# A change to a kernel

A Trainium2 kernel in raw Bass. Each change is traced through the code before it is run; then its result is given, and at the end why.

## The inputs

From the reference program:

~~~python
kernel_name = 'mk_dlrm_tower_d1_rec_r8_85b26d'
~~~

The reference program's inputs, by name, type and shape:

~~~text
dense_ctx: float32 [2048, 16]
ids: int32 [2048, 32]
tbl_0: float32 [1250, 256]
tbl_1: float32 [1250, 256]
tbl_2: float32 [12500, 256]
tbl_3: float32 [12500, 256]
tbl_4: float32 [1000, 256]
tbl_5: float32 [1250, 256]
tbl_6: float32 [12500, 256]
tbl_7: float32 [1000, 256]
tbl_8: float32 [1000, 256]
tbl_9: float32 [12500, 256]
tbl_10: float32 [1250, 256]
tbl_11: float32 [1250, 256]
tbl_12: float32 [1250, 256]
tbl_13: float32 [1000, 256]
tbl_14: float32 [1250, 256]
tbl_15: float32 [1250, 256]
tbl_16: float32 [1000, 256]
tbl_17: float32 [1250, 256]
tbl_18: float32 [1000, 256]
tbl_19: float32 [1250, 256]
tbl_20: float32 [1250, 256]
tbl_21: float32 [12500, 256]
tbl_22: float32 [1250, 256]
tbl_23: float32 [12500, 256]
tbl_24: float32 [1250, 256]
tbl_25: float32 [12500, 256]
tbl_26: float32 [1250, 256]
tbl_27: float32 [12500, 256]
tbl_28: float32 [1250, 256]
tbl_29: float32 [1000, 256]
tbl_30: float32 [1000, 256]
tbl_31: float32 [1000, 256]
W_top1: float32 [512, 512]
b_top1: float32 [512]
W_top2: float32 [512, 256]
b_top2: float32 [256]
W_top3: float32 [256, 1]
~~~

## The kernel

This version passes the check below.

~~~python
from contextlib import ExitStack
import concourse.bass as bass
from concourse import mybir
F32 = mybir.dt.float32
U32 = mybir.dt.uint32
ALU = mybir.AluOpType
ACT = mybir.ActivationFunctionType
P = 128
N_FIELDS = 32
QUAD = P // N_FIELDS
def dlrm_tower(nc, index_t, base_t, dense_t, table, w1_t, b1_t, w2, b2_t, w3_t, out):
    NQ = index_t.shape[1]
    D = table.shape[1]
    ND = dense_t.shape[1]
    H1, H2 = w2.shape
    HALVES = D // P
    UQ, FQ, TQ = 2, 8, P // QUAD
    UNITS, TILES = NQ // UQ, NQ // TQ
    UPF, FPT = FQ // UQ, TQ // FQ
    UPT = UPF * FPT
    M1C, M2C = H1 // P, H2 // P
    KC = N_FIELDS // QUAD
    ROWS, COLS = 16, 6
    EARLY = 16
    assert HALVES == 2 and ND <= N_FIELDS and UNITS % ROWS == 0
    with ExitStack() as ctx:
        def sb(name, shape, dt=F32):
            return ctx.enter_context(nc.sbuf_tensor(name, shape, dt))
        def pb(name, shape):
            return ctx.enter_context(nc.psum_tensor(name, shape, F32))
        def sem(name):
            return ctx.enter_context(nc.semaphore(name))
        raw = sb("raw", [P, NQ], U32)
        base = sb("base", [P, 1], U32)
        index = sb("index", [P, NQ], U32)
        rows = [sb(f"rows{r}", [P, UQ, D]) for r in range(ROWS)]
        cols = [sb(f"cols{r}", [P, HALVES, UQ, P]) for r in range(COLS)]
        pairs = [sb(f"pairs{p}", [P, KC, P]) for p in range(2)]
        hidden1 = sb("hidden1", [P, M1C, P])
        hidden2 = sb("hidden2", [P, M2C, P])
        score = sb("score", [1, TILES, P])
        w1_sb = sb("w1_sb", [P, KC, H1])
        w2_sb = sb("w2_sb", [P, M1C, H2])
        w3_sb = sb("w3_sb", [P, M2C])
        b1_sb = sb("b1_sb", [P, M1C])
        b2_sb = sb("b2_sb", [P, M2C])
        identity = sb("identity", [P, P])
        ps_turn = [pb(f"ps_turn{k}", [P, HALVES, UQ, P]) for k in range(2)]
        ps_gram = [pb(f"ps_gram{k}", [P, FQ, P]) for k in range(2)]
        ps_l1 = pb("ps_l1", [P, M1C, P])
        ps_l23 = pb("ps_l23", [P, 512])
        index_loaded = [sem(f"index_loaded{i}") for i in range(2)]
        index_ready = sem("index_ready")
        gathered = [sem(f"gathered{r}") for r in range(ROWS)]
        transposed, cols_ready = sem("transposed"), sem("cols_ready")
        gram_done, pairs_ready = sem("gram_done"), sem("pairs_ready")
        pairs_zeroed = sem("pairs_zeroed")
        dense_loaded = [sem(f"dense_loaded{p}") for p in range(2)]
        identity_zeroed, identity_ready = sem("identity_zeroed"), sem("identity_ready")
        w1_loaded, w_loaded = sem("w1_loaded"), sem("w_loaded")
        l1_done, hidden1_ready = sem("l1_done"), sem("hidden1_ready")
        l2_done, hidden2_ready = sem("l2_done"), sem("hidden2_ready")
        l3_done, score_ready = sem("l3_done"), sem("score_ready")
        stored = sem("stored")
        block = ctx.enter_context(nc.Block())
        @block.sync
        def _(sp):
            sp.dma_start(base[:, :], base_t).then_inc(index_loaded[0], 16)
            sp.dma_start(raw[:, 0:EARLY], index_t[:, 0:EARLY]).then_inc(index_loaded[0], 16)
            sp.dma_start(raw[:, EARLY:NQ], index_t[:, EARLY:NQ]).then_inc(index_loaded[1], 16)
            def load_dense(n):
                sp.dma_start(pairs[n % 2][0:ND, 0, :], dense_t[n]).then_inc(dense_loaded[n % 2], 16)
            sp.wait_ge(pairs_zeroed, 2)
            load_dense(0)
            load_dense(1)
            sp.dma_start(b1_sb[:, :], b1_t).then_inc(w_loaded, 16)
            sp.dma_start(b2_sb[:, :], b2_t).then_inc(w_loaded, 16)
            sp.dma_start(w3_sb[:, :], w3_t).then_inc(w_loaded, 16)
            sp.dma_start(w1_sb[:, :, :], w1_t).then_inc(w1_loaded, 16)
            sp.dma_start(w2_sb[:, :, :], w2.rearrange("(m p) n -> p m n", p=P)).then_inc(w_loaded, 16)
            for n in range(TILES):
                if n + 2 < TILES:
                    sp.wait_ge(l1_done, n + 1)
                    load_dense(n + 2)
                sp.wait_ge(score_ready, n + 1)
                sp.dma_start(out[n:n + 1, :], score[:, n, :]).then_inc(stored, 16)
            sp.wait_ge(stored, 16 * TILES)
        @block.gpsimd
        def _(pool):
            pool.memset(identity[:, :], 0.0).then_inc(identity_zeroed, 1)
            pool.wait_ge(identity_zeroed, 1)
            pool.affine_select(out=identity[:, :], in_=identity[:, :], compare_op=ALU.not_equal, fill=1.0,
                               base=0, pattern=[[-1, P]], channel_multiplier=1).then_inc(identity_ready, 1)
            pool.wait_ge(index_ready, 1)
            for u in range(UNITS):
                if UQ * u == EARLY:
                    pool.wait_ge(index_ready, 2)
                if u >= ROWS:
                    pool.wait_ge(transposed, u - ROWS + 1)
                for k in range(UQ):
                    q = UQ * u + k
                    pool.indirect_dma_start(
                        out=rows[u % ROWS][:, k, :], out_offset=None, in_=table,
                        in_offset=bass.IndirectOffsetOnAxis(ap=index[:, q:q + 1], axis=0),
                    ).then_inc(gathered[u % ROWS], 16)
        @block.tensor
        def _(pe):
            def transposes(u):
                pe.wait_ge(gathered[u % ROWS], 16 * UQ * (u // ROWS + 1))
                if u >= 2:
                    pe.wait_ge(cols_ready, u - 1)
                for h in range(HALVES):
                    for k in range(UQ):
                        last = pe.transpose(ps_turn[u % 2][:, h, k, :],
                                            rows[u % ROWS][:, k, h * P:(h + 1) * P], identity[:, :])
                last.then_inc(transposed, 1)
            def gram(u):
                f = u // UPF
                pe.wait_ge(cols_ready, u + 1)
                if u % UPF == 0 and f >= 2:
                    pe.wait_ge(pairs_ready, f - 1)
                for k in range(UQ):
                    for h in range(HALVES):
                        x = cols[u % COLS][:, h, k, :]
                        last = pe.matmul(ps_gram[f % 2][:, UQ * (u % UPF) + k, :], x, x,
                                         start=(h == 0), stop=(h == HALVES - 1))
                last.then_inc(gram_done, 1)
            def layer1(n):
                pe.wait_ge(pairs_ready, FPT * (n + 1))
                pe.wait_ge(dense_loaded[n % 2], 16 * (n // 2 + 1))
                if n == 0:
                    pe.wait_ge(w1_loaded, 16)
                else:
                    pe.wait_ge(hidden1_ready, n)
                for m in range(M1C):
                    for c in range(KC):
                        last = pe.matmul(ps_l1[:, m, :], w1_sb[:, c, m * P:(m + 1) * P], pairs[n % 2][:, c, :],
                                         start=(c == 0), stop=(c == KC - 1))
                last.then_inc(l1_done, 1)
            def layer2(n):
                pe.wait_ge(hidden1_ready, n + 1)
                if n == 0:
                    pe.wait_ge(w_loaded, 64)
                else:
                    pe.wait_ge(score_ready, n)
                for m in range(M2C):
                    for c in range(M1C):
                        last = pe.matmul(ps_l23[:, m * P:(m + 1) * P], w2_sb[:, c, m * P:(m + 1) * P],
                                         hidden1[:, c, :], start=(c == 0), stop=(c == M1C - 1))
                last.then_inc(l2_done, 1)
            def layer3(n):
                pe.wait_ge(hidden2_ready, n + 1)
                for m in range(M2C):
                    last = pe.matmul(ps_l23[0:1, H2:H2 + P], w3_sb[:, m:m + 1], hidden2[:, m, :],
                                     start=(m == 0), stop=(m == M2C - 1))
                last.then_inc(l3_done, 1)
            pe.wait_ge(identity_ready, 1)
            for u in range(UNITS):
                transposes(u)
                if u >= 1:
                    gram(u - 1)
                n, at = u // UPT - 1, u % UPT
                if n >= 0:
                    if at == 2:
                        layer1(n)
                    if at == 4:
                        layer2(n)
                    if at == 6:
                        layer3(n)
            gram(UNITS - 1)
            layer1(TILES - 1)
            layer2(TILES - 1)
            layer3(TILES - 1)
        @block.scalar
        def _(act):
            def evacuate(u):
                act.wait_ge(transposed, u + 1)
                if u >= COLS:
                    act.wait_ge(gram_done, u - COLS + 1)
                act.copy(cols[u % COLS][:, :, :, :], ps_turn[u % 2][:, :, :, :]).then_inc(cols_ready, 1)
            def relu1(n):
                act.wait_ge(l1_done, n + 1)
                if n == 0:
                    act.wait_ge(w_loaded, 64)
                else:
                    act.wait_ge(l2_done, n)
                for m in range(M1C):
                    last = act.activation(hidden1[:, m, :], ps_l1[:, m, :], ACT.Relu, bias=b1_sb[:, m:m + 1])
                last.then_inc(hidden1_ready, 1)
            for u in range(UNITS):
                evacuate(u)
                n, at = u // UPT - 1, u % UPT
                if n >= 0 and at == 3:
                    relu1(n)
            relu1(TILES - 1)
        @block.vector
        def _(dve):
            def make_index(i, q0, q1):
                dve.tensor_tensor(index[:, q0:q1], raw[:, q0:q1], base[:, 0:1].broadcast_to([P, q1 - q0]), ALU.add
                                  ).then_inc(index_ready, 1)
            def regroup(f):
                n, u = f // FPT, f % FPT
                dve.wait_ge(gram_done, UPF * (f + 1))
                if n >= 2 and u == 0:
                    dve.wait_ge(l1_done, n - 1)
                for q in range(QUAD):
                    c0 = 1 if q == 0 else 0
                    for j in range(QUAD):
                        last = dve.tensor_copy(
                            pairs[n % 2][N_FIELDS * q:N_FIELDS * (q + 1), c0:KC, TQ * j + FQ * u:TQ * j + FQ * (u + 1)]
                            .rearrange("p c g -> p g c"),
                            ps_gram[f % 2][N_FIELDS * j:N_FIELDS * (j + 1), :,
                                           N_FIELDS * j + KC * q + c0:N_FIELDS * j + KC * (q + 1)])
                last.then_inc(pairs_ready, 1)
            def relu2(n):
                dve.wait_ge(l2_done, n + 1)
                if n == 0:
                    dve.wait_ge(w_loaded, 64)
                for m in range(M2C):
                    last = dve.tensor_scalar(hidden2[:, m, :], ps_l23[:, m * P:(m + 1) * P], b2_sb[:, m:m + 1],
                                             0.0, ALU.add, ALU.max)
                last.then_inc(hidden2_ready, 1)
            def take_score(n):
                dve.wait_ge(l3_done, n + 1)
                dve.tensor_copy(score[:, n, :], ps_l23[0:1, H2:H2 + P]).then_inc(score_ready, 1)
            for p in range(2):
                dve.memset(pairs[p][0:N_FIELDS, 0, :], 0.0).then_inc(pairs_zeroed, 1)
            dve.wait_ge(index_loaded[0], 32)
            make_index(0, 0, EARLY)
            dve.wait_ge(index_loaded[1], 16)
            make_index(1, EARLY, NQ)
            for f in range(UNITS // UPF):
                regroup(f)
                n, at = f // FPT - 1, f % FPT
                if n >= 0 and at == 0:
                    relu2(n)
                    take_score(n)
            relu2(TILES - 1)
            take_score(TILES - 1)
def kernel(**inputs):
    import numpy as np
    import concourse.bacc as bacc
    from concourse.bass_utils import run_bass_kernel_spmd
    nc = bacc.Bacc("TRN2", target_bir_lowering=False, num_devices=1)
    arrays = {}
    def dram(name, a):
        a = np.ascontiguousarray(a)
        arrays[f"in_{name}"] = a
        return nc.dram_tensor(f"in_{name}", a.shape, mybir.dt.from_np(a.dtype), kind="ExternalInput").ap()
    ids = np.asarray(inputs["ids"])
    n_samples = ids.shape[0]
    tiles = n_samples // P
    rows = [inputs[f"tbl_{f}"].shape[0] for f in range(N_FIELDS)]
    starts = np.array([sum(rows[:f]) for f in range(N_FIELDS)], np.uint32)
    index_t = dram("index_t", ids.reshape(-1, P).T.astype(np.uint32))
    base_t = dram("base_t", np.tile(starts, QUAD).reshape(P, 1))
    table = dram("table", np.concatenate([np.asarray(inputs[f"tbl_{f}"]) for f in range(N_FIELDS)]))
    dense = np.asarray(inputs["dense_ctx"])
    nd = dense.shape[1]
    dense_t = dram("dense_t", dense.reshape(tiles, P // QUAD, QUAD, nd).transpose(0, 3, 2, 1).reshape(tiles, nd, P))
    w1 = np.asarray(inputs["W_top1"])
    kc = N_FIELDS // QUAD
    w1_t = np.zeros((QUAD, N_FIELDS, kc, w1.shape[1]), w1.dtype)
    for i in range(N_FIELDS):
        for k in range(i + 1, N_FIELDS):
            w1_t[k // kc, i, k % kc] = w1[i * (2 * N_FIELDS - 1 - i) // 2 + k - i - 1]
    w1_t[0, 0:nd, 0] = w1[N_FIELDS * (N_FIELDS - 1) // 2:]
    w1_t = dram("w1_t", w1_t.reshape(P, kc, -1))
    w2 = dram("W_top2", inputs["W_top2"])
    b1_t, b2_t, w3_t = (dram(n, np.asarray(inputs[n]).reshape(-1, P).T) for n in ("b_top1", "b_top2", "W_top3"))
    out = nc.dram_tensor("scores", (tiles, P), F32, kind="ExternalOutput").ap()
    dlrm_tower(nc, index_t, base_t, dense_t, table, w1_t, b1_t, w2, b2_t, w3_t, out)
    result = run_bass_kernel_spmd(nc, [arrays], core_ids=[0])
    scores = np.asarray(result.results[0]["scores"])
    return scores.reshape(tiles, QUAD, P // QUAD).transpose(0, 2, 1).reshape(n_samples, 1)
~~~

## The check

Each version is built for the chip and then run in the instruction-level simulator with its race detector on. The run must end, and the outputs must be finite and agree with the reference within bounds. A version can fail by a data race, a semaphore race, a deadlock, NaN or inf, wrong values, a read of memory that it has not written, or a refusal by the build. The simulator fills memory that was never written with NaN and refuses most reads of bytes that still belong to an earlier tile. The race detector takes semaphore waits and drains, with what follows from them, as order. Queue order serves between TensorE's matmuls and transposes, except in the row-tile case below; on another engine it does not order a compute instruction's write after an earlier compute instruction's read, whatever the distance. It also counts as data races, when nothing orders them, two engines on one PSUM bank and 32-partition quadrant, reads included; two matmuls from different row tiles of one tiling mode into one bank and quadrant; and two Pool instructions in which different Q7 cores both read or both write the same 16 partitions, the cores being counted from each operand's start partition. A wait on an engine's compute instruction covers its earlier compute instructions. Most reads of SBUF or PSUM bytes last written under another tensor's name are refused, padding included.

## Change 1, to the kernel above

~~~diff
--- before.py
+++ after.py
@@ -14,7 +14,7 @@
     ND = dense_t.shape[1]
     H1, H2 = w2.shape
     HALVES = D // P
-    UQ, FQ, TQ = 2, 8, P // QUAD
+    UQ, FQ, TQ = 2, 16, P // QUAD
     UNITS, TILES = NQ // UQ, NQ // TQ
     UPF, FPT = FQ // UQ, TQ // FQ
     UPT = UPF * FPT
@@ -46,7 +46,7 @@
         b2_sb = sb("b2_sb", [P, M2C])
         identity = sb("identity", [P, P])
         ps_turn = [pb(f"ps_turn{k}", [P, HALVES, UQ, P]) for k in range(2)]
-        ps_gram = [pb(f"ps_gram{k}", [P, FQ, P]) for k in range(2)]
+        ps_gram = [pb(f"ps_gram{k}", [P, FQ, N_FIELDS]) for k in range(2)]
         ps_l1 = pb("ps_l1", [P, M1C, P])
         ps_l23 = pb("ps_l23", [P, 512])
         index_loaded = [sem(f"index_loaded{i}") for i in range(2)]
@@ -121,9 +121,10 @@
                     pe.wait_ge(pairs_ready, f - 1)
                 for k in range(UQ):
                     for h in range(HALVES):
-                        x = cols[u % COLS][:, h, k, :]
-                        last = pe.matmul(ps_gram[f % 2][:, UQ * (u % UPF) + k, :], x, x,
-                                         start=(h == 0), stop=(h == HALVES - 1))
+                        for j in range(QUAD):
+                            x = cols[u % COLS][:, h, k, N_FIELDS * j:N_FIELDS * (j + 1)]
+                            last = pe.matmul(ps_gram[f % 2][N_FIELDS * j:N_FIELDS * (j + 1), UQ * (u % UPF) + k, :],
+                                             x, x, start=(h == 0), stop=(h == HALVES - 1))
                 last.then_inc(gram_done, 1)
             def layer1(n):
                 pe.wait_ge(pairs_ready, FPT * (n + 1))
@@ -209,8 +210,7 @@
                         last = dve.tensor_copy(
                             pairs[n % 2][N_FIELDS * q:N_FIELDS * (q + 1), c0:KC, TQ * j + FQ * u:TQ * j + FQ * (u + 1)]
                             .rearrange("p c g -> p g c"),
-                            ps_gram[f % 2][N_FIELDS * j:N_FIELDS * (j + 1), :,
-                                           N_FIELDS * j + KC * q + c0:N_FIELDS * j + KC * (q + 1)])
+                            ps_gram[f % 2][N_FIELDS * j:N_FIELDS * (j + 1), :, KC * q + c0:KC * (q + 1)])
                 last.then_inc(pairs_ready, 1)
             def relu2(n):
                 dve.wait_ge(l2_done, n + 1)
~~~

### Trace

**Step 1. The hunks.**
- `UQ, FQ, TQ = 2, 16, P // QUAD`: FQ goes from 8 to 16. UPF goes from 4 to 8, FPT from 4 to 2; UPT stays 16. This touches every wait that uses UPF or FPT, and the DVE test `at == 0`.
- `ps_gram[k]` becomes `[P, FQ, N_FIELDS]`, that is [128, 16, 32] fp32.
- `gram`: each 128-wide matmul becomes four 32-wide ones, writing partitions 32j to 32j+31 of `ps_gram[f % 2]`.
- `regroup`: the source columns lose the `N_FIELDS * j` offset.

**Step 2. PSUM space.** `ps_gram[k]` was 8·128·4 = 4096 bytes per partition, two banks. It is now 16·32·4 = 2048 bytes, one bank each. The footprint falls by two banks. Each matmul output is 32 fp32 = 128 bytes within that bank, so none crosses a bank edge.

**Step 3. Do the starts erase partial sums in the shared bank?** All 16 slots now share one bank, and the Trainium skill's PSUM page states that `first_mm` clears the bits of the whole bank over the quadrants written. For k=0 the order is h=0 with j=0,1,2,3 (start), then h=1 with j=0,1,2,3 (no start). In quadrant j, the matmuls between its start and its accumulate are all on other quadrants, so quadrant j is not cleared. The h=1 matmul finds its 32 columns' bits set and adds. For k=1 the start clears bits for slot 0, but slot 0 is finished and its data stays. `for j` being inside `for h` does no harm here.

**Step 4. Operands of the new matmuls.** The stationary x is [128, 32] and the moving x is [128, 32], both SBUF from partition 0, so K=128 and the row tile is the same for all. Outputs start at partitions 0, 32, 64, 96, which are the column tile positions listed as legal. Column tiles may use disjoint partitions of one bank; there are no different row tiles here. Whether the builder derives position 96 by itself is not printed; nothing shown refuses it.

**Step 5. Values in `regroup`.** Formerly block (j, j) of the 128×128 Gram sat at columns 32j to 32j+31. Now that same block occupies columns 0 to 31 of quadrant j. For q=3, c0=0 the source is columns 24:32; for q=0, c0=1 it is 1:8. The source is [32, 16, 8 or 7] and the destination, after rearrange, [32, 16, 8 or 7]. Destination columns 32j+16u with u = 0, 1 cover 32j to 32j+31. Every pairs column is written, and the values agree.

**Step 6. Reuse of `ps_gram`.** `gram(16)` has f=2, u%8=0, so it waits for `pairs_ready` 1, which is regroup(0) finished reading bank 0. `gram(24)`, f=3, waits for 2. Meanwhile DVE reads regroup(f) only after `gram_done` 8(f+1), when all eight units of that bank are complete. PE then writes the other bank. No conflict on one bank.

**Step 7. Reuse of `pairs`.** `regroup(4)` has n=2, u=0 and waits `l1_done` 1, the layer1(0) that read pairs[0]. `layer1(n)` waits `pairs_ready` 2(n+1), the last regroup of tile n. Both counts follow FPT.

**Step 8. Can PE and DVE still meet?** The PE loop places layers by `at = u % UPT`: layer1 at 2, layer2 at 4, layer3 at 6, with UPT=16 as before. DVE places relu2(n) after regroup(f) with f % FPT == 0. The question is whether the regroup in front of relu2(0) needs grams that PE issues after layer3(0).

DVE sequence now: regroup(0), regroup(1), regroup(2), then at f=2, n = 2//2 − 1 = 0 and at = 0, so `relu2(0)` and `take_score(0)`. regroup(2) begins with `dve.wait_ge(gram_done, UPF * (f + 1))` = 8·3 = 24.

PE sequence: at u=16, gram(15) brings `gram_done` to 16. At u=18, gram(17) makes 18, then layer1(0) waits `pairs_ready` 2; regroup(1) needs `gram_done` 16, so it is met. At u=20, gram(19) makes 20, then layer2(0) waits `hidden1_ready` 1. ACT runs relu1(0) after evacuate(19), whose waits are `transposed` 20 and `gram_done` 14; both are met. At u=22, gram(21) makes `gram_done` 22, then layer3(0) runs `pe.wait_ge(hidden2_ready, n + 1)` = 1.

`hidden2_ready` is first incremented by relu2(0), which stands behind regroup(2) in the DVE stream, held at 24. The increments 23 and 24 come from gram(22) and gram(23), issued at u=23 and u=24, behind layer3(0) in the PE stream. PE waits for DVE and DVE waits for PE: a cycle.

With the old constants, relu2(0) followed regroup(4), waiting for 4·5 = 20, which gram(19) gave at u=20, before layer3 at u=22. The step from 20 to 24 passes the 22 available.

**Step 9. Does the loop reach u=22?** `load_dense(1)` indexes `dense_t[1]`, so TILES is at least 2 and UNITS at least 32. u=22 is reached, and regroup(2) exists because UNITS // UPF is at least 4. The cycle does not depend on timing.

**Step 10. Others around the stall.** ACT goes on to evacuate(22), which needs transposes(22), already issued at u=22; evacuate(23) waits for `transposed` 24 and stops. The pool gathers stop on `transposed`; SP waits for `score_ready` 1. None of them increments `gram_done` or `hidden2_ready`, so nothing breaks the cycle.

**Step 11. Weighing.** The bank sharing, column tiles, offsets and buffer reuse all close. The remaining doubt is a builder rule on the output at partition 96, which nothing printed supports. The certain fault is that layer3(0) at u=22 waits for a DVE result held for `gram_done` 24, with `gram_done` stuck at 22. The forecast is a deadlock on every schedule.

Verdict before the run: it deadlocks (chance of passing: 3 in 100).

### Result

The version deadlocked.

~~~text
DeadlockException: Deadlock detected!
simulate(): machine quiescent with 25 timeline(s) still parked — deadlock:
  core 0 I-2469: parked on SemWait { wait: SyncWait { sync_type: semaphore, id: 133, ant_name: Some("hidden2_ready"), wait_mode: sem_ge_imm, wait_value: Some(1), wait_reg: None }, receive_overhead_ns: 29 }
  core 0 I-392: parked on SemWait { wait: SyncWait { sync_type: semaphore, id: 119, ant_name: Some("transposed"), wait_mode: sem_ge_imm, wait_value: Some(24), wait_reg: None }, receive_overhead_ns: 8 }
  core 0 I-66: parked on SemWait { wait: SyncWait { sync_type: semaphore, id: 135, ant_name: Some("score_ready"), wait_mode: sem_ge_imm, wait_value: Some(1), wait_reg: None }, receive_overhead_ns: 0 }
  core 0 I-8668: parked on SemWait { wait: SyncWait { sync_type: semaphore, id: 119, ant_name: Some("transposed"), wait_mode: sem_ge_imm, wait_value: Some(24), wait_reg: None }, receive_overhead_ns: 4 }
  core 0 I-9499: parked on SemWait { wait: SyncWait { sync_type: semaphore, id: 121, ant_name: Some("gram_done"), wait_mode: sem_ge_imm, wait_value: Some(24), wait_reg: None }, receive_overhead_ns: 7 }
[cut]
~~~

## Trying a fix

Step 8 found it: `hidden2_ready` parked at 1 is layer3(0), and `gram_done` parked at 24 is regroup(2). Repair: issue layer3 no earlier than gram(23), at `at == UPF`. Moving relu2 ahead of regroup would also do, but makes regroup wait for layer 2.

~~~diff
--- before.py
+++ after.py
@@ -167,5 +167,5 @@
                     if at == 4:
                         layer2(n)
-                    if at == 6:
+                    if at == UPF:
                         layer3(n)
             gram(UNITS - 1)
~~~

At u=24 gram(23) precedes layer3(0), so regroup(2) gets 24 and relu2(0) can run. transposes(24) needs only evacuate(22), and gram(24) only regroup(1). Later layer2(1) at u=36 waits for score 1, and regroup(3) feeds layer1(1) at u=34, so both waits close. The last tile is handled after the loop. The remaining risk is what the deadlock hid: the steps behind the stall under the race detector, and the output values. Chance of passing: 90 in 100.

The patched version passed the check.

The run confirms the cure in the simulator; the patched version was not run on a chip. Layer 3 is issued two units later, and the change is kept whole. Placing relu2 before the regroup, the other place, was not run. The forecast's two uses of "only" are false: `transposes(24)` also waits on `gathered[8]` for 64, and `gram(24)` also waits for `cols_ready` 25.

## Why change 1 failed

The rule comes from the code: an engine's stream stops at an unmet wait, and `gram_done` rises once per `gram`. Before the change UPF was 4, and gram(19), at u = 20, met the regroup in front of relu2(0) before layer3(0) was reached. A chip would hang too: the Trainium skill's page on debugging hangs lists an unsatisfiable set of semaphore waits as a cause.

The trace in hindsight. The forecast of a deadlock was right. Steps 8 and 10 hold: step 8 decided it by counting, and step 10 placed the other parked waits. Step 4 left open whether the builder accepts an output at partition 96: this version was built and simulated up to the stall, so it does. Steps 3, 5 and 6, on bank sharing, values and buffer reuse, are borne out in the simulator by the patched version, which keeps those lines and passes.

To carry over. When a batch size changes that scales one engine's waits, recount every fixed loop position on the other engine that waits for the result behind them: the increments issued before that position must reach the new threshold.
